# A change to a kernel

A Trainium2 kernel in raw Bass. Each change is traced through the code before it is run; then its result is given, and at the end why.

## The inputs

The reference program's inputs, by name, type and shape:

~~~text
L0_attn_x: float32 [4, 1024, 128]
L0_attn_Wq: float32 [128, 128]
L0_attn_bq: float32 [128]
L0_attn_Wk: float32 [128, 128]
L0_attn_bk: float32 [128]
L0_attn_Wv: float32 [64, 128]
L0_attn_bv: float32 [64]
L0_attn_Wqv: float32 [512, 128]
L0_attn_bqv: float32 [512]
L0_attn_Ws: float32 [1, 40]
L0_attn_bs: float32 [1]
L0_attn_Wf: float32 [128, 128]
L0_attn_bf: float32 [128]
L0_attn_Wr1: float32 [256, 128]
L0_attn_br1: float32 [256]
L0_attn_Wr2: float32 [128, 256]
L0_attn_br2: float32 [128]
L0_attn_g1: float32 [128]
L0_attn_b1: float32 [128]
L0_attn_g2: float32 [128]
L0_attn_b2: float32 [128]
L0_ffn_W1: float32 [512, 128]
L0_ffn_b1: float32 [512]
L0_ffn_W2: float32 [128, 512]
L0_ffn_b2: float32 [128]
~~~

## The kernel

This version passes the check below. Parts that the changes do not touch are left out, as marked.

~~~python
import numpy as np
import concourse.bass as bass
from concourse import mybir
from contextlib import ExitStack
FP32 = mybir.dt.float32
BF16 = mybir.dt.bfloat16
ALU = mybir.AluOpType
ACT = mybir.ActivationFunctionType
AX = mybir.AxisListType
ds = bass.ds
BATCH, SEQ, DIM = 4, 1024, 128
HEADS, HD, R, QK = 16, 8, 8, 32
HIDDEN, FF = 2 * DIM, 4 * DIM
P = 128
TB = SEQ // P
TILES = BATCH * TB
U = BATCH * HEADS
SLOTS = 4
GROUPS = U // SLOTS
GPB = HEADS // SLOTS
VW = R * HD
# ... lines 22 to 38 left out
def spread(ap, n):
    return ap.unsqueeze(2).to_broadcast([ap.shape[0], ap.shape[1], n])
def again(ap, n):
    return ap.unsqueeze(1).to_broadcast([ap.shape[0], n, ap.shape[1]])
class Resident:
    def __init__(self, nc, ctx):
        def sb(name, shape, dtype=FP32):
            return ctx.enter_context(nc.sbuf_tensor(name, shape, dtype))
# ... lines 47 to 49 left out
        self.qs = sb("qs_all", [P, TILES, HEADS])
# ... lines 51 to 66 left out
    def load(self, sp, u, b, slot):
        sp.dma_start(self.k_op[slot][0:PROD_ROWS, :], self.k_parts[ds(u, 1)].rearrange("u c d s -> u (c d) s")
                     .to_broadcast([PARTS, PARTS * HD, SEQ])).then_inc(self.operands_in[slot], DMA)
        for m in range(PARTS):
            sp.dma_start(self.q_op[slot][m * PARTS * HD:(m + 1) * PARTS * HD, :],
                         self.q_parts[m, ds(u, 1)].to_broadcast([PARTS, HD, SEQ])).then_inc(self.operands_in[slot], DMA)
        sp.dma_start(self.v_op[slot][:, :, :], self.v[:, ds(b * TB, TB), :]).then_inc(self.operands_in[slot], DMA)
class Projections:
    def __init__(self, nc, ctx, res, name, ring, turned, qk, v):
        def sb(what, shape, dtype=FP32):
            return [ctx.enter_context(nc.sbuf_tensor(f"{name}_{what}{r}", shape, dtype)) for r in range(ring)]
        self.banks = len(turned)
        def sem(what):
            return ctx.enter_context(nc.semaphore(f"{name}_{what}"))
        self.nc, self.res, self.ring = nc, res, ring
# ... lines 82 to 85 left out
        self.shift = sb("shift", [P, 2, PAIR])
# ... lines 87 to 96 left out
        self.part_ready = [sem(f"part{c}_ready") for c in range(PARTS)]
        self.rest_ready, self.biased = sem("rest_ready"), sem("biased")
        self.stored = sem("stored")
        self.stood = sem("stood")
# ... lines 101 to 108 left out
    def stats(self, dve, n, tile, which):
        src = (self.res.x, self.res.y)[which]
        if which == 1:
            dve.wait_ge(self.y_ready, n + 1).then_inc(self.stood, 1)
        for c in range(PAIR):
            last = self.nc.vector.bn_stats(self.stats_buf[self.at(n)][:, which, c, :],
                                           src[:, ds(tile + c, 1), :].rearrange("p t d -> p (t d)"))
        last.then_inc(self.stats_done, 1)
    def moments(self, dve, n, which):
        dve.wait_ge(self.stats_done, 2 * n + which + 1).then_inc(self.stood, 1)
# ... lines 119 to 123 left out
        for c in range(PAIR):
            mean, var = m[:, which, c, 0:1], m[:, which, c, 1:2]
            self.nc.vector.tensor_scalar(mean, mean, -1.0, None, ALU.mult)
            last = self.nc.vector.tensor_scalar(var, var, EPS, None, ALU.add)
        last.then_inc(self.var_ready, 1)
    def normalize(self, act, n, tile, which):
        res, a = self.res, self.at(n)
        if which == 1:
            self.wait_left(act, self.z_turned, n)
        act.wait_ge(self.rstd_ready, 2 * n + which + 1).then_inc(self.stood, 1)
        for c in range(PAIR):
            src = (res.x, res.y)[which][:, ds(tile + c, 1), :].rearrange("p t d -> p (t d)")
            dst = (res.y[:, ds(tile + c, 1), :].rearrange("p t d -> p (t d)") if which == 0
                   else self.z[a][:, c, :])
            last = self.nc.scalar.activation(dst, src, ACT.Identity, bias=self.shift[a][:, which, c:c + 1],
                                             scale=self.rstd[a][:, which, c:c + 1])
        last.then_inc((self.y_ready, self.z_ready)[which], 1)
    def take_values(self, dve, n, tile):
        dve.wait_ge(self.v_done, n + 1)
        tiles = self.v_bank[self.bank_at(n)][:, 0:PAIR_COLS].rearrange("p (c w) -> p c w", w=P)
        self.nc.vector.tensor_tensor(self.res.v[:, ds(tile, PAIR), :], tiles[:, :, 0:VW],
                                     again(self.res.rows[:, R_BV:R_BV + VW], PAIR), ALU.add)
        self.nc.vector.tensor_tensor(self.res.qs[:, ds(tile, PAIR), :], tiles[:, :, VW:VW + HEADS],
                                     again(self.res.qs_bias[:, :], PAIR), ALU.add).then_inc(self.v_ready, 1)
    def rest(self, engine, n, c):
# ... lines 149 to 152 left out
        engine.tensor_tensor(dst, self.full[a][:, :, :], self.parts[a][:, 2 - c, :, :], ALU.subtract).then_inc(done, 1)
    def rstd_of(self, pool, n, which):
        pool.wait_ge(self.var_ready, 2 * n + which + 1)
        a, done = self.at(n), 2 * n + which + 1
        m, rstd, shift = self.moment[a], self.rstd[a][:, which, :], self.shift[a][:, which, :]
# ... lines 158 to 160 left out
        pool.tensor_tensor(shift, m[:, which, :, 0], rstd, ALU.mult).then_inc(self.rstd_ready, 1)
    def add_biases(self, pool, n, tile):
        res = self.res
        pool.wait_ge(self.z_ready, n + 1).then_inc(self.stood, 1)
        for all_, row in ((res.y, R_BF), (res.x, R_BR2)):
            t = all_[:, ds(tile, PAIR), :]
            pool.tensor_tensor(t, t, again(res.rows[:, row:row + DIM], PAIR), ALU.add).then_inc(self.biased, 1)
# ... lines 168 to 204 left out
    def part(self, act, n, c):
# ... lines 206 to 212 left out
    def store(self, queue, n, pair, q, k, stored):
        queue.wait_ge(self.part_ready[2], n + 1)
        heads, cols = ds(pair // (TB // PAIR) * HEADS, HEADS), ds(pair % (TB // PAIR) * PAIR_COLS, PAIR_COLS)
# ... lines 216 to 220 left out
            queue.dma_start(self.res.k_parts[heads, c, :, cols], parts[:, c, 1, :]).then_inc(stored, DMA)
class Mixing:
    def __init__(self, nc, ctx, res):
        def sb(name, shape, dtype=FP32):
            return ctx.enter_context(nc.sbuf_tensor(name, shape, dtype))
        def sem(name):
            return ctx.enter_context(nc.semaphore(name))
        self.nc, self.res = nc, res
        self.mix_in = sb("mix_in", [P, 2, TB, SLOTS, VW])
        self.product = sb("product", [P, TB * SLOTS, R, HD])
        self.den = sb("den", [P, TB, SLOTS])
        self.rden = sb("rden", [P, TB, SLOTS])
        self.logit = sb("logit", [P, TB * SLOTS, R])
        self.top = sb("top", [P, TB * SLOTS])
        self.total = sb("total", [P, TB * SLOTS])
        self.turn_bank = None
        self.mix_in_ready, self.den_turned = sem("mix_in_ready"), sem("den_turned")
        self.den_ready, self.rden_ready = sem("den_ready"), sem("rden_ready")
        self.logit_product, self.logit_sum, self.logit_scaled, self.logit_ready = (
            sem("logit_product"), sem("logit_sum"), sem("logit_scaled"), sem("logit_ready"))
        self.top_ready, self.logit_shifted, self.mix_exp = sem("top_ready"), sem("logit_shifted"), sem("mix_exp")
        self.total_ready, self.rtotal_ready, self.norm_ready, self.weight_ready = (
            sem("total_ready"), sem("rtotal_ready"), sem("norm_ready"), sem("weight_ready"))
        self.mixed, self.att_done = sem("mixed"), sem("att_done")
        self.stood = sem("stood_pool")
    def step(self, dve, G, b, g, what, first=0, end=TB):
        part = slice(first * SLOTS, end * SLOTS)
        flat = lambda x: x[:, :, :].rearrange("p e s -> p (e s)")
        if what == "denominators":
            dve.wait_ge(self.den_turned, G + 1)
            sums = self.turn_bank[:, :].rearrange("p (e k s) -> p e s k", k=2, s=32)[:, :, 0:SLOTS, :]
            self.nc.vector.tensor_reduce(self.den[:, :, :], sums, AX.X, ALU.add).then_inc(self.den_ready, 1)
            dve.wait_ge(self.den_ready, G + 1)
            self.nc.vector.reciprocal(flat(self.rden), flat(self.den)).then_inc(self.rden_ready, 1)
        elif what == "logit sums":
# ... lines 256 to 280 stand in the diff
                                         ALU.add).then_inc(self.total_ready, 1)
        elif what == "normalizers":
            dve.wait_ge(self.total_ready, G + 1)
            self.nc.vector.reciprocal(self.total[:, :], self.total[:, :]).then_inc(self.rtotal_ready, 1)
# ... lines 285 to 294 stand in the diff
                self.res.att[:, ds(b * TB + first, end - first), ds(g * SLOTS * HD, SLOTS * HD)]
                .rearrange("p e (s d) -> p e s d", d=HD),
# ... lines 297 to 302 stand in the diff
        pool.wait_ge(self.mix_in_ready, SLOTS * G + SLOTS)
        pool.wait_ge(self.att_done, G + 1).then_inc(self.stood, 1)
        pool.tensor_tensor(
            self.product[:, :, :, :].rearrange("p m r d -> p (m r) d"), self.values_of(G),
            again(self.res.rows[:, R_WS + QK:R_WS + QK + HD], TB * SLOTS * R),
            ALU.mult).then_inc(self.logit_product, 1)
    def mix(self, pool, G):
        pool.wait_ge(self.weight_ready, G + 1).then_inc(self.stood, 1)
        pool.tensor_tensor(
            self.product[:, :, :, :].rearrange("p m r d -> p (m r) d"), self.values_of(G),
            spread(self.logit[:, :, :].rearrange("p m r -> p (m r)"), HD),
            ALU.mult).then_inc(self.mixed, 1)
    def exps(self, act, G):
        act.wait_ge(self.logit_shifted, G + 1)
        self.nc.scalar.activation(self.logit[:, :, :], self.logit[:, :, :], ACT.Exp).then_inc(self.mix_exp, 1)
class FeedForwardWeights:
    def __init__(self, nc, ctx, res):
        def sb(name, shape, dtype=FP32):
            return ctx.enter_context(nc.sbuf_tensor(name, shape, dtype))
        def sem(name):
            return ctx.enter_context(nc.semaphore(name))
        self.nc, self.res = nc, res
        self.wr1_n, self.wr2_n = sb("wr1_n", [P, HIDDEN // P, DIM]), sb("wr2_n", [P, HIDDEN])
        self.w1_n, self.w2_n = sb("w1_n", [P, FF // P, DIM]), sb("w2_n", [P, FF])
        self.wr1T, self.wr2T = sb("wr1T", [P, HIDDEN]), sb("wr2T", [P, HIDDEN])
        self.w1T, self.w2T = sb("w1T", [P, FF]), sb("w2T", [P, FF])
        self.ones = sb("ff_ones", [P, P])
        self.absum = sb("absum", [P, 2])
        self.scale = sb("scale", [P, 2, 2])
        self.above, self.below = sb("above", [P, FF]), sb("below", [P, FF])
        self.loaded, self.turned, self.copied = sem("ff_loaded"), sem("ff_turned"), sem("ff_copied")
        self.absum_ready, self.absum_total = sem("absum_ready"), sem("absum_total")
        self.scale_ready, self.tern_step = sem("scale_ready"), sem("tern_step")
    def load(self, sp, a):
        for dst, src in ((self.w1_n[:, :, :], a["W1"].rearrange("(k p) d -> p k d", p=P)),
# ... lines 338 to 366 left out
    def sum_rows(self, dve):
        dve.wait_ge(self.copied, 2)
        for n, w in enumerate((self.w1T, self.w2T)):
            self.nc.vector.tensor_reduce(self.absum[:, n:n + 1], w[:, :], AX.X, ALU.add,
# ... lines 371 to 375 left out
    def scales(self, dve, bank):
        dve.wait_ge(self.absum_total, 1)
        v, scale = self.nc.vector, self.scale
        v.tensor_scalar(scale[:, :, 0], bank[1][:, 0:2], 1.0 / (FF * DIM), 1e-8, ALU.mult,
                        ALU.max).then_inc(self.scale_ready, 1)
        dve.wait_ge(self.scale_ready, 1)
        v.tensor_scalar(scale[:, :, 1], scale[:, :, 0], -0.5, None, ALU.mult).then_inc(self.scale_ready, 1)
        dve.wait_ge(self.scale_ready, 2)
        v.tensor_scalar(scale[:, :, 0], scale[:, :, 0], 0.5, None, ALU.mult).then_inc(self.scale_ready, 1)
    def ternary(self, dve, n):
# ... lines 386 to 393 left out
        v.tensor_tensor(above, above, below, ALU.subtract).then_inc(done, 1)
        dve.wait_ge(done, 5 * n + 3)
        v.tensor_tensor(above, above, w, ALU.subtract).then_inc(done, 1)
        dve.wait_ge(done, 5 * n + 4)
        v.tensor_tensor(w, w, above, ALU.add).then_inc(done, 1)
def block_tiles(r, j):
    return r[:, ds(j * BLOCK_TILES, BLOCK_TILES), :]
def block_tile(r, j, c):
    return r[:, ds(j * BLOCK_TILES + c, 1), :].rearrange("p t d -> p (t d)")
# ... lines 403 to 408 left out
class BlockNorm:
    def __init__(self, nc, ctx, res, name, src):
        def sb(what, shape):
            return ctx.enter_context(nc.sbuf_tensor(f"{name}_{what}", shape, FP32))
        def sem(what):
            return ctx.enter_context(nc.semaphore(f"{name}_{what}"))
        self.nc, self.res, self.src = nc, res, src
# ... lines 416 to 421 left out
        self.stood = sem("stood")
    def moments(self, dve, j):
# ... lines 424 to 427 left out
        dve.wait_ge(self.stats_ready, j + 1).then_inc(self.stood, 1)
# ... lines 429 to 432 left out
        v.tensor_scalar(self.moment[:, :, 1], self.moment[:, :, 1], EPS, None, ALU.add).then_inc(self.var_ready, 1)
# ... lines 434 to 437 left out
    def normalize(self, dve, j):
# ... lines 439 to 441 left out
        for c in range(BLOCK_TILES):
            last = self.nc.vector.tensor_scalar(self.normed[:, c, :], block_tile(self.src, j, c),
                                                self.moment[:, c, 0:1], self.rstd[:, c:c + 1],
                                                ALU.subtract, ALU.mult)
# ... lines 446 to 449 left out
class AttentionOutput:
    def __init__(self, nc, ctx, res, mix):
        def sem(name):
            return ctx.enter_context(nc.semaphore(name))
        self.nc, self.res, self.mix = nc, res, mix
# ... lines 455 to 458 left out
        self.projected, self.x2_ready, self.stood = sem("projected"), sem("x2_ready"), sem("ff_stood")
    def copy(self, act, j):
        if not isinstance(j, int) or j > 0:
            act.wait_ge(self.turned, j).then_inc(self.stood, 1)
        if not isinstance(j, int):
            act.wait_ge(self.mix.att_done, GROUPS + (j + SEQ // HALF) // BLOCKS).then_inc(self.stood, 1)
# ... lines 465 to 477 left out
    def add(self, dve, j, bank):
        dve.wait_ge(self.projected, j + 1)
        y = block_tiles(self.res.y, j)
        self.nc.vector.tensor_tensor(y, split(bank), y, ALU.add).then_inc(self.x2_ready, 1)
        dve.wait_ge(self.x2_ready, j + 1).then_inc(self.stood, 1)
        self.norm.moments(dve, j)
def prepare(nc, res, a):
    ctx = ExitStack()
    with ctx:
        def sb(name, shape, dtype=FP32):
            return ctx.enter_context(nc.sbuf_tensor(name, shape, dtype))
        def sem(name):
            return ctx.enter_context(nc.semaphore(name))
# ... lines 491 to 498 left out
        bank = [ctx.enter_context(nc.psum_tensor(f"prep{n}", [P, HALF], FP32)) for n in range(8)]
        project = Projections(nc, ctx, res, "first", PAIRS_BEFORE, turned=bank[0:2], qk=bank[2:4], v=bank[4:6])
# ... lines 501 to 516 left out
        weights = [(wq_n[:, :], a["Wq"]), (wk_n[:, :], a["Wk"]), (wv_n[:, :], a["Wv"]),
                   (wqv_n[:, :, :], a["Wqv"].rearrange("(k p) d -> p k d", p=P))]
        for at, name, n in ((C_BQ, "bq", 1), (C_BK, "bk", 1), (C_G1, "g1", 1), (C_B1, "b1", 1),
                            (C_G2, "g2", 1), (C_B2, "b2", 1), (C_BR1, "br1", HIDDEN // P),
                            (C_FB1, "fb1", FF // P), (C_BQV, "bqv", QK * HEADS // P)):
            weights.append((cols_n[at:at + n, :], a[name].rearrange("(n p) -> n p", p=P)))
        for n in range(P // QK):
            weights.append((ws_col[n * QK:(n + 1) * QK, :], a["Ws"][0, 0:QK].rearrange("(p n) -> p n", n=1)))
# ... lines 525 to 530 left out
        def _(sp):
# ... lines 532 to 537 left out
            for dst, src in weights[0::2]:
# ... lines 539 to 581 left out
        def _(act):
            for dst, src in weights[1::2]:
# ... lines 584 to 593 left out
            for n in range(PAIRS_BEFORE + 1):
                if n + 1 < PAIRS_BEFORE:
                    project.take_turned(act, n + 1)
                if n < PAIRS_BEFORE:
                    for m in range(2):
                        project.take_qk(act, n, m)
                    project.part(act, n, 0)
                if n > 0:
                    project.part(act, n - 1, 1)
# ... lines 603 to 606 left out
        def _(pe):
            pe.wait_ge(ident_ready, 4)
            pe.wait_ge(weights_in, DMA * len(weights))
# ... lines 610 to 638 left out
        def _(dve):
            dve.memset(ones[:, :], 1.0)
            dve.memset(res.proj[:, VW + HEADS:P], 0.0).then_inc(proj_ready, 1)
            def moments(n, which):
# ... lines 643 to 655 left out
                part = moment[:, cuts[n]:cuts[n + 1], 1]
                nc.vector.tensor_scalar(part, part, EPS, None, ALU.add).then_inc(var_ready, 1)
            def normalize(n, which):
                dve.wait_ge(rstd_ready, 2 * which + n + 1)
                for t in range(cuts[n], cuts[n + 1]):
                    dst = res.y[:, t, :] if which == 0 else project.z[t // PAIR][:, t % PAIR, :]
                    last = nc.vector.tensor_scalar(dst, (res.x, res.y)[which][:, t, :], moment[:, t, 0:1],
                                                   rstd[:, t:t + 1], ALU.subtract, ALU.mult)
# ... lines 664 to 673 left out
            dve.wait_ge(weights_in, DMA * len(weights))
            dve.wait_ge(ident_ready, 4)
            nc.vector.tensor_scalar(sel[:, :], sel[:, :], ws_col[:, 0:1], None, ALU.mult).then_inc(sel_ready, 1)
# ... lines 677 to 679 left out
            for k in range(QK * HEADS // P):
                last = nc.vector.tensor_scalar(sel_b[:, k * SLOTS:(k + 1) * SLOTS], sel[:, :],
                                               res.colsT[:, C_BQV + k:C_BQV + k + 1], None, ALU.mult)
            last.then_inc(selb_ready, 1)
            dve.wait_ge(ws_summed, 1)
            nc.vector.tensor_scalar(res.proj[:, VW:VW + HEADS], bank[5][:, 0:HEADS], QK ** -0.5, None,
                                    ALU.mult).then_inc(proj_ready, 1)
# ... lines 687 to 689 left out
            nc.vector.tensor_scalar(res.qs_bias[:, :], bank[7][:, 128:128 + HEADS], QK ** -0.5,
                                    res.rows[:, R_BS:R_BS + 1], ALU.mult, ALU.add).then_inc(qsb_ready, 1)
# ... lines 692 to 697 left out
def attention(nc, res, mix, joined, ffw, a):
    ctx = ExitStack()
    with ctx:
        def sb(name, shape, dtype=FP32):
            return ctx.enter_context(nc.sbuf_tensor(name, shape, dtype))
        def pb(name, shape):
            return ctx.enter_context(nc.psum_tensor(name, shape, FP32))
        def sem(name):
            return ctx.enter_context(nc.semaphore(name))
# ... lines 707 to 732 left out
        mix_in, mix_in_ready, att_done = mix.mix_in, mix.mix_in_ready, mix.att_done
        mix.turn_bank = turn_bank
# ... lines 735 to 737 left out
        def _(sp):
# ... lines 739 to 742 left out
            def group(G, first, last, along):
                for s in range(SLOTS):
                    u = G * SLOTS + s
                    if s == 1 and not first and not last:
                        sp.wait_ge(project.stored, STORES * DMA * (G if along else PAIRS_ALONG))
                        sp.wait_ge(project.v_ready, G if along else PAIRS_ALONG)
                    if not (last and s >= 1):
                        if not (first and s == 0):
                            sp.wait_ge(pv_done, TB * u)
                        nxt = G if s < 1 else G + 1
                        res.load(sp, nxt * SLOTS + (s + 3) % SLOTS, nxt // GPB, (s + 3) % SLOTS)
# ... lines 754 to 768 left out
        def _(pe):
# ... lines 770 to 800 left out
            def denominators(u, slot):
# ... lines 802 to 816 left out
            def turn_den(G):
# ... lines 818 to 821 left out
                last.then_inc(mix.den_turned, 1)
            def group(G, first, last, along):
                for s in range(SLOTS):
                    u = G * SLOTS + s
                    before = not (first and s == 0)
                    ahead = not (last and s >= 2)
                    Gv, sv, sp_ = (G if s < 2 else G + 1), (s + 2) % SLOTS, (s - 1) % SLOTS
                    for t in range(TB):
# ... lines 830 to 836 left out
                        if t > 0:
                            if t == 1 and not (first and s < 2):
                                pe.wait_ge(mix_in_ready, u - 1)
                            values(u, s, t - 1)
                        elif before:
                            values(u - 1, sp_, TB - 1)
                        if t == 2 and not (last and s == SLOTS - 1):
                            if s == 1 and not first:
                                pe.wait_ge(mix.den_ready, G)
# ... lines 846 to 848 left out
                        if t == 6 and before:
                            if s == 1 and not first:
                                pe.wait_ge(denT_ready, G)
                            denominators(u - 1, sp_)
                            turn_out(u - 1, sp_ % 2)
                        if t == 0 and s == 1 and not first:
# ... lines 855 to 896 left out
            denominators(U - 1, SLOTS - 1)
            turn_den(GROUPS - 1)
        @block.scalar
        def _(act):
            def take_out(u, parity):
                act.wait_ge(pv_done, TB * u + TB)
                nc.scalar.activation(outT[parity][:, :], out_bank[parity][:, :], ACT.Copy).then_inc(outT_ready, 1)
            def take_turned(u, G, slot):
                act.wait_ge(out_turned, u + 1)
                nc.scalar.activation(mix_in[:, ds(G % 2, 1), :, slot, :].rearrange("p g e w -> p (g e) w"),
                                     out_bank[slot % 2][:, :].rearrange("p (e w) -> p e w", w=VW),
                                     ACT.Copy).then_inc(mix_in_ready, 1)
            def take_den(G):
                act.wait_ge(den_done, SLOTS * G + SLOTS)
                nc.scalar.activation(denT[:, :], den_bank[:, :], ACT.Copy).then_inc(denT_ready, 1)
            def take_rows(w, parity, slot_before, G_before):
                act.wait_ge(max_turned, w + 1)
                if slot_before is not None:
                    act.wait_ge(max_in[slot_before], DMA * (G_before + 1))
                nc.scalar.activation(max_rows[parity][:, :], turn_bank[0:MAX_PARTS * TB, 0:P],
                                     ACT.Copy).then_inc(max_rows_ready, 1)
            def group(G, first, last, along):
                for s in range(SLOTS):
                    u = G * SLOTS + s
                    before = not (first and s == 0)
                    for t in range(TB):
                        for h in range(2):
                            if h == 0 and before:
                                act.wait_ge(pv_done, TB * u - TB + t + 1)
                                act.wait_ge(pair_done, TB // 2 * u - TB // 2 + t // 2 + 1)
                            act.wait_ge(col_scored, 2 * TB * u + 2 * t + h + 1)
                            nc.scalar.activation(prob[:, t, h * HALF:(h + 1) * HALF], col_bank[h][:, :],
                                                 ACT.Exp).then_inc(exp_done, 1)
                        if t == 2 and not (last and s == SLOTS - 1):
                            sent = s >= 1 or not first
                            take_rows(u + 1, (s + 1) % 2, (s - 1) % SLOTS if sent else None, G if s >= 1 else G - 1)
                        if t == 1 and before:
                            take_out(u - 1, (s - 1) % 2)
                        if t == 7 and before:
                            if s == 1 and not first:
                                act.wait_ge(att_done, G)
# ... lines 938 to 944 stand in the diff
                        if along and (s, t) == (1, 2):
                            project.normalize(act, G, (G + PAIRS_BEFORE) * PAIR, 1)
                        if along and (s, t) == (1, 7):
                            project.take_turned(act, G)
                        if last and (s, t) == (2, 1):
                            ffw.take_ternary(act, row_bank)
                        if last and (s, t) == (2, 6):
                            ffw.take_relu(act, row_bank)
                        if last and (s, t) == (3, 2):
                            joined.copy(act, 0)
                        if last and (s, t) == (3, 4):
                            joined.take(act, 0, row_bank[1])
                        if along and (s, t) == (2, 5):
                            for m in range(2):
                                project.take_qk(act, G, m)
                        if along and (s, t) == (3, 0):
                            project.part(act, G, 0)
                        if along and (s, t) == (3, 4):
                            project.part(act, G, 1)
            take_rows(0, 0, None, 0)
            group(0, True, False, True)
            with act.Fori(1, PAIRS_ALONG) as G:
                group(G, False, False, True)
            with act.Fori(PAIRS_ALONG, GROUPS - 1) as G:
                group(G, False, False, False)
            group(GROUPS - 1, False, True, False)
            take_out(U - 1, 1)
            take_turned(U - 1, GROUPS - 1, SLOTS - 1)
            take_den(GROUPS - 1)
        @block.vector
        def _(dve):
            def row_max(v, parity, t, h):
                dve.wait_ge(row_scored, 2 * TB * v + 2 * t + h + 1)
                nc.vector.tensor_reduce(rowmax[:, parity, t, h:h + 1], row_bank[h][:, :], AX.X,
                                        ALU.max).then_inc(max_done, 1)
            def split_max(w, parity, step):
                reduce = nc.vector.tensor_reduce
                high, low = max_part(parity, 0), max_part(parity, 1)
                if step == 0:
                    dve.wait_ge(max_done, 2 * TB * w + 2 * TB)
                    reduce(high, rowmax[:, parity, :, :], AX.X, ALU.max)
                    reduce(pieces[:, :, 0], rowmax[:, parity, :, :], AX.X, ALU.max).then_inc(high_ready, 1)
                elif step == 1:
                    dve.wait_ge(high_ready, w + 1)
                    reduce(pieces[:, :, 1], high.unsqueeze(2), AX.X, ALU.max, negate=True).then_inc(pieces_ready, 1)
                else:
                    dve.wait_ge(pieces_ready, w + 1)
                    with nc.allow_low_precision(reason="the low part of a maximum is stored in bfloat16"):
                        reduce(low, pieces[:, :, :], AX.X, ALU.add).then_inc(max_split, 1)
            PLAN = {
# ... lines 995 to 1011 stand in the diff
                    u = G * SLOTS + s
                    before = not (first and s == 0)
                    ahead = not (last and s >= 2)
                    for t in range(TB):
                        for h in range(2):
                            if ahead:
                                row_max(u + 2, s % 2, t, h)
                            if 2 * t + h < 3 and not (last and s == SLOTS - 1):
                                split_max(u + 1, (s + 1) % 2, 2 * t + h)
                        if not first:
                            for step in PLAN.get((s, t), ()):
                                mix.step(dve, G - 1, (G - 1) // GPB, (G - 1) % GPB, *step)
                        if last and (s, t) == (2, 2):
                            ffw.sum_rows(dve)
                        if last and (s, t) == (2, 5):
                            ffw.scales(dve, row_bank)
                        if last and (s, t) in ((2, 6), (2, 7)):
                            ffw.ternary(dve, t - 6)
                        if last and (s, t) == (3, 7):
                            joined.add(dve, 0, row_bank[0])
                        if along:
                            tile = (G + PAIRS_BEFORE) * PAIR
                            if (s, t) == (0, 0):
                                project.stats(dve, G, tile, 0)
                            elif (s, t) == (0, 1):
                                project.moments(dve, G, 0)
                            elif (s, t) == (0, 5):
                                project.stats(dve, G, tile, 1)
                            elif (s, t) == (0, 6):
                                project.moments(dve, G, 1)
                            elif (s, t) == (3, 0):
                                project.take_values(dve, G, tile)
            dve.memset(ffw.ones[:, :], 1.0)
            dve.sem_inc(att_done, 1)
            dve.memset(max_parts[:, :, :], 0.0)
            dve.memset(onehot[:, :, :], 0.0).then_inc(onehot_set, 1)
            dve.wait_ge(onehot_set, 1)
            for s in range(SLOTS):
                last = dve.memset(onehot[:, s, s:s + 1], 1.0)
            last.then_inc(onehot_set, 1)
            for v in range(2):
                for t in range(TB):
                    for h in range(2):
                        row_max(v, v, t, h)
                if v == 0:
                    for step in range(3):
                        split_max(0, 0, step)
            group(0, True, False, True)
            with dve.Fori(1, PAIRS_ALONG) as G:
                group(G, False, False, True)
            with dve.Fori(PAIRS_ALONG, GROUPS - 1) as G:
                group(G, False, False, False)
            group(GROUPS - 1, False, True, False)
            joined.norm.normalize(dve, 0)
            mix.step(dve, GROUPS - 1, BATCH - 1, GPB - 1, "denominators")
        @block.gpsimd
        def _(pool):
            def pairs(u, slot, k, known_free):
                pool.wait_ge(exp_done, 2 * TB * u + 4 * k + 4)
                if not known_free:
                    if k % 2 == 0:
                        pool.wait_ge(den_done, u - 1)
                    else:
                        pool.wait_ge(quad_in[k // 2], DMA * u)
                dst = quad[:, slot % 2, k // 2, :] if k % 2 == 0 else addend[:, k // 2, :]
                pool.tensor_tensor(dst, prob[:, 2 * k, :], prob[:, 2 * k + 1, :], ALU.add).then_inc(pair_done, 1)
            def quads(u, slot, k):
                pool.wait_ge(pair_done, TB // 2 * u + 2 * k + 2).then_inc(mix.stood, 1)
                pool.dma_start(quad[:, slot % 2, k, :], addend[:, k, :], accum_op=ALU.add).then_inc(quad_in[k], DMA)
            def group(G, first, along):
                for s in range(SLOTS):
# ... lines 1083 to 1094 stand in the diff
                            project.rstd_of(pool, G, 1)
                        if along and s == 1 and k == 2:
                            project.add_biases(pool, G, (G + PAIRS_BEFORE) * PAIR)
                        if along and s == 3 and k in (0, 2):
                            project.rest(pool, G, k // 2)
            for all_, row in ((res.y, R_BF), (res.x, R_BR2)):
                t = all_[:, 0:PAIR * PAIRS_BEFORE, :]
                pool.tensor_tensor(t, t, again(res.rows[:, row:row + DIM], PAIR * PAIRS_BEFORE), ALU.add)
            group(0, True, True)
            with pool.Fori(1, PAIRS_ALONG) as G:
                group(G, False, True)
            with pool.Fori(PAIRS_ALONG, GROUPS) as G:
                group(G, False, False)
            joined.norm.root(pool, 0)
def feed_forward(nc, res, mix, joined, ffw, out):
    ctx = ExitStack()
    with ctx:
        def sb(name, shape, dtype=FP32):
            return ctx.enter_context(nc.sbuf_tensor(name, shape, dtype))
        def sem(name):
            return ctx.enter_context(nc.semaphore(name))
        T, N = BLOCK_TILES, BLOCKS
        HT, FT = HIDDEN // P, FF // P
        LAG = 3
        G = GROUPS - 1
        norm2, norm3 = joined.norm, BlockNorm(nc, ctx, res, "norm3", res.x)
        onT, hT = sb("onT", [P, HALF]), sb("hT", [P, HT, HALF])
        x3nT, gT = sb("x3nT", [P, HALF]), sb("gT", [P, FT, HALF])
        y_out = sb("y_out", [P, T, DIM])
        psum = lambda name: ctx.enter_context(nc.psum_tensor(name, [P, HALF], FP32))
        turn_bank, turn2_bank = psum("ff_turn_bank"), psum("ff_turn2_bank")
        mid_bank, down_bank = psum("mid_bank"), psum("down_bank")
        wide = [psum(f"wide{n}") for n in range(FT)]
        hidden_done, reduced, up_done, down_done = (sem("hidden_done"), sem("reduced"), sem("up_done"),
                                                    sem("down_done"))
# ... lines 1130 to 1132 left out
        y_ready, y_stored = sem("y_ready"), sem("y_stored")
        stood = sem("fed_stood")
        block = ctx.enter_context(nc.Block())
        def live(j):
            return not isinstance(j, int) or 0 <= j < N
        def steps(engine, step, extra=None):
            for k in range(1, LAG + 1):
                step(k)
                if extra:
                    extra(k)
            with engine.Fori(LAG + 1, N) as k:
                step(k)
            for k in range(N, N + LAG):
                step(k)
        @block.sync
        def _(sp):
            rows = out.rearrange("b (t p) d -> (b t) p d", p=P)
            def step(k):
                if live(k - 3):
                    sp.wait_ge(y_ready, k - 2)
                    sp.dma_start(rows[ds((k - 3) * T, T)].rearrange("t p d -> p t d"),
                                 y_out[:, :, :]).then_inc(y_stored, DMA)
            steps(sp, step)
            sp.wait_ge(y_stored, DMA * N)
        @block.gpsimd
        def _(pool):
            def add_fb2(j):
                pool.wait_ge(norm3.ready, j + 1).then_inc(stood, 1)
                x = block_tiles(res.x, j)
                pool.tensor_tensor(x, x, again(res.rows[:, R_FB2:R_FB2 + DIM], T), ALU.add).then_inc(fb2_added, 1)
            def step(k):
                if live(k - 2):
                    norm3.root(pool, k - 2)
                if live(k):
                    norm2.root(pool, k)
# ... lines 1168 to 1176 stand in the diff
            def up(j):
                for f in range(FT):
                    if f == 0:
                        pe.wait_ge(x3nT_ready, j + 1)
                    nc.tensor.matmul(wide[f][:, :], ffw.w1T[:, f * P:(f + 1) * P], x3nT[:, :],
                                     start=True, stop=True).then_inc(up_done, 1)
            def down(j):
                pe.wait_ge(gelu_done, FT * j + FT)
                if not isinstance(j, int) or j > 0:
                    pe.wait_ge(y_ready, j)
                for c in range(T):
                    for f in range(FT):
                        last = nc.tensor.matmul(down_bank[:, c * P:(c + 1) * P], gT[:, f, c * P:(c + 1) * P],
                                                ffw.w2T[:, f * P:(f + 1) * P], start=(f == 0), stop=(f == FT - 1))
                last.then_inc(down_done, 1)
            def hidden(j):
                pe.wait_ge(onT_ready, j + 1)
                for f in range(HT):
                    nc.tensor.matmul(wide[f][:, :], ffw.wr1T[:, f * P:(f + 1) * P], onT[:, :],
                                     start=True, stop=True).then_inc(hidden_done, 1)
            def reduce(j):
                pe.wait_ge(hT_ready, HT * j + HT)
                if live(j + 1):
                    pe.wait_ge(joined.x2_ready, j + 2)
                for c in range(T):
                    for f in range(HT):
                        last = nc.tensor.matmul(mid_bank[:, c * P:(c + 1) * P], hT[:, f, c * P:(c + 1) * P],
                                                ffw.wr2T[:, f * P:(f + 1) * P], start=(f == 0), stop=(f == HT - 1))
                last.then_inc(reduced, 1)
            def step(k):
                if live(k - 3):
                    up(k - 3)
                if live(k):
                    if not isinstance(k, int) or k > 2:
                        pe.wait_ge(x3nT_ready, k - 2)
# ... lines 1212 to 1228 left out
        def _(act):
# ... lines 1230 to 1239 left out
            def step(k):
                if live(k):
                    joined.copy(act, k)
                if live(k - 3):
                    gelu(k - 3)
                if live(k):
                    joined.take(act, k, turn_bank)
                if live(k - 1):
                    act.wait_ge(norm2.turned, k)
                    nc.scalar.activation(onT[:, :], turn2_bank[:, :], ACT.Identity,
                                         bias=res.colsT[:, C_B2:C_B2 + 1],
                                         scale=res.colsT[:, C_G2:C_G2 + 1]).then_inc(onT_ready, 1)
                    relu(k - 1)
                if live(k - 2):
                    act.wait_ge(norm3.turned, k - 1)
                    nc.scalar.activation(x3nT[:, :], turn_bank[:, :], ACT.Copy).then_inc(x3nT_ready, 1)
            def extra(k):
                if k == 2:
                    mix.exps(act, G)
            steps(act, step, extra)
        @block.vector
        def _(dve):
            def fed(j):
                dve.wait_ge(reduced, j + 1)
                x, y = block_tiles(res.x, j), block_tiles(res.y, j)
                nc.vector.tensor_tensor(y, split(mid_bank), y, ALU.add).then_inc(x3_part, 1)
                dve.wait_ge(x3_part, j + 1)
                nc.vector.tensor_tensor(x, x, y, ALU.add).then_inc(x3_ready, 1)
                dve.wait_ge(x3_ready, j + 1).then_inc(stood, 1)
                norm3.moments(dve, j)
            def result(j):
                dve.wait_ge(down_done, j + 1)
                dve.wait_ge(fb2_added, j + 1)
                if not isinstance(j, int) or j > 0:
                    dve.wait_ge(y_stored, DMA * j)
# ... lines 1275 to 1284 stand in the diff
                    for what in MIXING.get((k, place), ()):
                        mix.step(dve, G, BATCH - 1, GPB - 1, what)
            def step(k):
                if live(k - 2):
                    fed(k - 2)
                    mixing(k, 3)
                    norm3.normalize(dve, k - 2)
                if live(k):
                    joined.add(dve, k, mid_bank)
                    mixing(k, 2)
                if live(k - 3):
                    result(k - 3)
                if live(k):
                    norm2.normalize(dve, k)
                mixing(k, "end")
            steps(dve, step)
def build(nc, args, out):
    ctx = ExitStack()
    with ctx:
        res = Resident(nc, ctx)
        prepare(nc, res, args)
        mix = Mixing(nc, ctx, res)
        ffw = FeedForwardWeights(nc, ctx, res)
        joined = AttentionOutput(nc, ctx, res, mix)
        attention(nc, res, mix, joined, ffw, args)
        feed_forward(nc, res, mix, joined, ffw, out)
_NAMES = {
    "L0_attn_x": "x", "L0_attn_Wq": "Wq", "L0_attn_bq": "bq", "L0_attn_Wk": "Wk", "L0_attn_bk": "bk",
    "L0_attn_Wv": "Wv", "L0_attn_bv": "bv", "L0_attn_Wqv": "Wqv", "L0_attn_bqv": "bqv", "L0_attn_Ws": "Ws",
    "L0_attn_bs": "bs", "L0_attn_Wf": "Wf", "L0_attn_bf": "bf", "L0_attn_Wr1": "Wr1", "L0_attn_br1": "br1",
    "L0_attn_Wr2": "Wr2", "L0_attn_br2": "br2", "L0_attn_g1": "g1", "L0_attn_b1": "b1", "L0_attn_g2": "g2",
    "L0_attn_b2": "b2", "L0_ffn_W1": "W1", "L0_ffn_b1": "fb1", "L0_ffn_W2": "W2", "L0_ffn_b2": "fb2",
}
def kernel(**inputs):
    import numpy as _np
# ... lines 1320 to 1328 left out
    out = nc.dram_tensor("out", (BATCH, SEQ, DIM), _mybir.dt.float32, kind="ExternalOutput").ap()
# ... lines 1330 to 1332 left out
~~~

## The check

Each version is built for the chip and then run in the instruction-level simulator with its race detector on. The run must end, and the outputs must be finite and agree with the reference within bounds. A version can fail by a data race, a semaphore race, a deadlock, NaN or inf, wrong values, a read of memory that it has not written, or a refusal by the build. The simulator fills memory that was never written with NaN and refuses most reads of bytes that still belong to an earlier tile. The race detector takes semaphore waits and drains, with what follows from them, as order. Queue order serves between TensorE's matmuls and transposes, except in the row-tile case below; on another engine it does not order a compute instruction's write after an earlier compute instruction's read, whatever the distance. It also counts as data races, when nothing orders them, two engines on one PSUM bank and 32-partition quadrant, reads included; two matmuls from different row tiles of one tiling mode into one bank and quadrant; and two Pool instructions in which different Q7 cores both read or both write the same 16 partitions, the cores being counted from each operand's start partition. A wait on an engine's compute instruction covers its earlier compute instructions. Most reads of SBUF or PSUM bytes last written under another tensor's name are refused, padding included.

## Change 1, to the kernel above

~~~diff
--- before.py
+++ after.py
@@ -256,25 +256,9 @@
             dve.wait_ge(self.logit_product, G + 1)
             self.nc.vector.tensor_reduce(self.logit[:, part, :], self.product[:, part, :, :], AX.X,
                                          ALU.add).then_inc(self.logit_sum, end - first)
-        elif what == "logits over denominators":
-            dve.wait_ge(self.logit_sum, TB * G + TB)
-            dve.wait_ge(self.rden_ready, G + 1)
-            self.nc.vector.tensor_tensor(self.logit[:, :, :], self.logit[:, :, :], spread(flat(self.rden), R),
-                                    ALU.mult).then_inc(self.logit_scaled, 1)
-        elif what == "query part":
-            dve.wait_ge(self.logit_scaled, G + 1)
-            self.nc.vector.tensor_tensor(
-                self.logit[:, :, :].rearrange("p (e s) r -> p e s r", s=SLOTS),
-                self.logit[:, :, :].rearrange("p (e s) r -> p e s r", s=SLOTS),
-                self.res.qs[:, ds(b * TB, TB), ds(g * SLOTS, SLOTS)].unsqueeze(3)
-                .to_broadcast([P, TB, SLOTS, R]), ALU.add).then_inc(self.logit_ready, 1)
         elif what == "maxima":
             dve.wait_ge(self.logit_ready, G + 1)
             self.nc.vector.tensor_reduce(self.top[:, :], self.logit[:, :, :], AX.X, ALU.max).then_inc(self.top_ready, 1)
-        elif what == "shift":
-            dve.wait_ge(self.top_ready, G + 1)
-            self.nc.vector.tensor_tensor(self.logit[:, :, :], self.logit[:, :, :], spread(self.top[:, :], R),
-                                    ALU.subtract).then_inc(self.logit_shifted, 1)
         elif what == "totals":
             dve.wait_ge(self.mix_exp, G + 1)
             self.nc.vector.tensor_reduce(self.total[:, :], self.logit[:, :, :], AX.X,
@@ -285,10 +269,6 @@
             dve.wait_ge(self.rtotal_ready, G + 1)
             self.nc.vector.tensor_tensor(self.total[:, :], self.total[:, :], flat(self.rden),
                                          ALU.mult).then_inc(self.norm_ready, 1)
-        elif what == "weights":
-            dve.wait_ge(self.norm_ready, G + 1)
-            self.nc.vector.tensor_tensor(self.logit[:, :, :], self.logit[:, :, :], spread(self.total[:, :], R),
-                                    ALU.mult).then_inc(self.weight_ready, 1)
         elif what == "output":
             dve.wait_ge(self.mixed, G + 1)
             last = self.nc.vector.tensor_reduce(
@@ -297,6 +277,26 @@
                 self.product[:, part, :, :].rearrange("p (e s) r d -> p e s d r", s=SLOTS), AX.X, ALU.add)
             if end == TB:
                 last.then_inc(self.att_done, 1)
+    def logits(self, pool, G, b, g):
+        flat = lambda x: x[:, :, :].rearrange("p e s -> p (e s)")
+        pool.wait_ge(self.logit_sum, TB * G + TB)
+        pool.wait_ge(self.rden_ready, G + 1).then_inc(self.stood, 1)
+        pool.tensor_tensor(self.logit[:, :, :], self.logit[:, :, :], spread(flat(self.rden), R),
+                           ALU.mult).then_inc(self.logit_scaled, 1)
+        pool.wait_ge(self.logit_scaled, G + 1).then_inc(self.stood, 1)
+        pool.tensor_tensor(
+            self.logit[:, :, :].rearrange("p (e s) r -> p e s r", s=SLOTS),
+            self.logit[:, :, :].rearrange("p (e s) r -> p e s r", s=SLOTS),
+            self.res.qs[:, ds(b * TB, TB), ds(g * SLOTS, SLOTS)].unsqueeze(3)
+            .to_broadcast([P, TB, SLOTS, R]), ALU.add).then_inc(self.logit_ready, 1)
+    def shift(self, pool, G):
+        pool.wait_ge(self.top_ready, G + 1).then_inc(self.stood, 1)
+        pool.tensor_tensor(self.logit[:, :, :], self.logit[:, :, :], spread(self.top[:, :], R),
+                           ALU.subtract).then_inc(self.logit_shifted, 1)
+    def weights(self, pool, G):
+        pool.wait_ge(self.norm_ready, G + 1).then_inc(self.stood, 1)
+        pool.tensor_tensor(self.logit[:, :, :], self.logit[:, :, :], spread(self.total[:, :], R),
+                           ALU.mult).then_inc(self.weight_ready, 1)
     def values_of(self, G):
         return self.mix_in[:, ds(G % 2, 1), :, :, :].rearrange("p g e s (r d) -> p (g e s r) d", d=HD)
     def logit_products(self, pool, G):
@@ -938,7 +938,7 @@
                             take_turned(u - 1, G if s > 0 else G - 1, (s - 1) % SLOTS)
                         if t == 7 and s == 0 and not first:
                             take_den(G - 1)
-                        if t == 5 and s == 2 and not first:
+                        if t == 7 and s == 2 and not first:
                             mix.exps(act, G - 1)
                         if along and (s, t) == (0, 4):
                             project.normalize(act, G, (G + PAIRS_BEFORE) * PAIR, 0)
@@ -995,17 +995,13 @@
                 (1, 1): [("denominators",)],
                 (1, 4): [("logit sums", 0, 1)],
                 (1, 5): [("logit sums", 1, 2)],
-                (1, 6): [("logit sums", 2, 5)],
-                (1, 7): [("logit sums", 5, 8)],
-                (2, 2): [("logits over denominators",), ("query part",)],
+                (1, 6): [("logit sums", 2, 6)],
+                (1, 7): [("logit sums", 6, 8)],
                 (2, 3): [("maxima",)],
-                (2, 4): [("shift",)],
-                (2, 6): [("totals",), ("normalizers",)],
-                (3, 0): [("weights",)],
-                (3, 4): [("output", 0, 1)],
-                (3, 5): [("output", 1, 3)],
-                (3, 6): [("output", 3, 5)],
-                (3, 7): [("output", 5, 8)],
+                (3, 0): [("totals",), ("normalizers",)],
+                (3, 5): [("output", 0, 2)],
+                (3, 6): [("output", 2, 6)],
+                (3, 7): [("output", 6, 8)],
             }
             def group(G, first, last, along):
                 for s in range(SLOTS):
@@ -1083,12 +1079,17 @@
                     u = G * SLOTS + s
                     if s == 1 and not first:
                         mix.logit_products(pool, G - 1)
+                    if s == 2 and not first:
+                        mix.logits(pool, G - 1, (G - 1) // GPB, (G - 1) % GPB)
                     if s == 3 and not first:
+                        mix.weights(pool, G - 1)
                         mix.mix(pool, G - 1)
                     for k in range(TB // 2):
                         pairs(u, s, k, first and (s == 0 or (s == 1 and k % 2 == 0)))
                         if k % 2 == 1:
                             quads(u, s, k // 2)
+                        if k == 1 and s == 2 and not first:
+                            mix.shift(pool, G - 1)
                         if along and s == 0 and k == 0:
                             project.rstd_of(pool, G, 0)
                         if along and s == 0 and k == 2:
@@ -1168,9 +1169,13 @@
                 if live(k - 2):
                     add_fb2(k - 2)
             def extra(k):
+                if k == 2:
+                    mix.shift(pool, G)
                 if k == 3:
+                    mix.weights(pool, G)
                     mix.mix(pool, G)
             mix.logit_products(pool, G)
+            mix.logits(pool, G, BATCH - 1, GPB - 1)
             steps(pool, step, extra)
         @block.tensor
         def _(pe):
@@ -1275,10 +1280,8 @@
                 nc.vector.tensor_tensor(y_out[:, :, :], split(down_bank), block_tiles(res.x, j),
                                         ALU.add).then_inc(y_ready, 1)
             MIXING = {(1, "end"): ["logit sums"],
-                      (2, 3): ["logits over denominators", "query part"],
-                      (2, 2): ["maxima", "shift"],
+                      (2, 2): ["maxima"],
                       (3, 3): ["totals", "normalizers"],
-                      (3, 2): ["weights"],
                       (3, "end"): ["output"]}
             def mixing(k, place):
                 if isinstance(k, int):
~~~

### Trace

1. The hunks in order.
- `Mixing.step` loses "logits over denominators", "query part", "shift" and "weights". These touched `logit`, `rden`, `res.qs`, `top`, `total` and incremented semaphores `logit_scaled`, `logit_ready`, `logit_shifted`, `weight_ready`.
- New methods `logits`, `shift` and `weights` issue the same operations on Pool, with `stood` increments on waits.
- ACT `mix.exps` moves from (s,t)=(2,5) to (2,7).
- `PLAN` on DVE drops the moved steps. Logit sums split 1, 1, 4, 2; totals and normalizers go to (3,0); output splits 2, 4, 2 from (3,5).
- Pool's `group` calls `logits` at the head of s=2, `shift` after k=1 of s=2, and `weights` before `mix` at s=3.
- Feed-forward Pool calls `mix.logits(pool, G, ...)` before `steps`; `extra` gains `shift` at k=2 and `weights` at k=3.
- Feed-forward `MIXING` loses the moved entries.

2. Names and operands. Does a new method shadow a buffer? The printed constructor of `Mixing` sets no attribute `logits`, `shift` or `weights`; the `shift` buffer belongs to `Projections`. All operands are SBUF fp32, and the Trainium skill's PSUM page forbids GpSimd only PSUM. `turn_bank`, the PSUM operand, stays in the DVE step "denominators". The operands are legal.

3. Counts. The slices 0:1, 1:2, 2:6, 6:8 add 1+1+4+2 = 8 to `logit_sum`, which is TB. `logits` waits for `TB * G + TB`: 8 for G=0, 64 for G=7, 128 for G=15. Output slices 0:2, 2:6, 6:8 cover 0..8, and only the last increments `att_done`. The counts agree.

4. `logit` ordering in attention.
- `logits` waits on DVE's `logit_sum`, multiplies, waits on `logit_scaled`, then adds `qs`. That own-engine wait is needed, since the GPSIMD page of the Trainium skill says consecutive Pool instructions do not form a barrier between cores.
- DVE maxima waits on `logit_ready`; Pool `shift` waits on `top_ready`; ACT `exps` waits on `logit_shifted`; totals waits on `mix_exp`; `weights` waits on `norm_ready`; `mix` waits on `weight_ready`.
- The next group's logit sums write `logit` after `logit_product`, a Pool increment later than `mix`.

Every write has a preceding wait that covers its readers.

5. Do `rden`, `top`, `total` and `qs` now race across engines?
- The next `rden` write follows DVE's wait on `logit_ready`, issued after Pool's read of `rden`.
- The next `top` write waits on a later `logit_ready`, and the next `total` write waits on `mix_exp`, which descends from a later Pool `shift`.
- `normalizers` reads `rden`; its `rden_ready` wait left DVE, but Pool made it before `logit_ready`, on which DVE waited.
- `qs` is written by DVE's `take_values`, in `prepare` or at (3,0) of earlier groups, before the logit sums that Pool waited for.

Those reads are covered.

6. `product`: `mix` overwrites what logit sums read. Pool's `weights` waits on `norm_ready`, a DVE increment after all logit sums, and `mix` follows through `weight_ready`. Covered.

7. Can attention's order of waits close a cycle? Take a middle group G=5.
- Pool at the head of s=2 waits for DVE (1,7). By then Pool has issued all pairs of s=1, and DVE up to (1,7) asks nothing of Pool's s=2.
- `shift` at k=1 needs DVE (2,3) and exps through t=3; ACT reaches (2,7) without it.
- DVE (3,0) needs `mix_exp` from (2,7); Pool's s=3 head needs DVE (3,0); output at (3,5) needs `mixed`.

In group 0, `not first` skips these calls; in group 15 they act on group 14. Some PE lines are left out, but no cycle appears in the printed waits.

8. Feed-forward, Pool queue. The order is `mix.logit_products(pool, G)`, then `mix.logits(pool, G, BATCH - 1, GPB - 1)`, then `steps(pool, step, extra)`. With G=15, `logits` stands at `pool.wait_ge(self.logit_sum, TB * G + TB)`, value 128. After attention, groups 0..14 have given 15*8 = 120. The missing 8 must come from DVE in this block.

9. Feed-forward, DVE queue. `MIXING` holds `(1, "end"): ["logit sums"]`. In DVE's `step(1)`: `live(-1)` is false, so no `fed`; `live(1)` runs `joined.add(dve, 1, mid_bank)`, which ends in `moments(dve, 1)`; `live(-2)` is false; then `norm2.normalize(dve, 1)`; and only then `mixing(k, "end")`. So the 8 increments come after normalize(1).

10. What does normalize(1) need? It reads `self.rstd[:, c:c + 1]`. `norm2` is `joined.norm`, and the printed calls of its `root` are `joined.norm.root(pool, 0)` at the end of attention and `norm2.root(pool, k)` in Pool's `step`. Root 0 precedes this block; root 1 is in Pool's `step(1)`. The wait inside `normalize` falls in left-out lines 439 to 441. Yet `rstd` has one copy per norm and is made on Pool from the moments of block 1, whose `var_ready` comes from `joined.add(dve, 1, ...)`. DVE therefore has to wait for root 1 to be ordered at all in the version that passes.

11. Is the meeting a cycle? Pool stands in `logits` for `logit_sum` 128 and so has not reached `step(1)`, where root 1 lies. DVE stands in normalize(1) for root 1 and so has not reached logit sums, which would bring 120 to 128. Each queue issues in order, and no other engine increments `logit_sum`. Before the change Pool ran only `logit_products` ahead of `steps`, and the logit arithmetic was on DVE at (2,3), after `step(1)`; the edge from Pool back to DVE is new. The cycle holds on every schedule.

12. Remaining places. `shift` in `extra(2)` waits on maxima at (2,2) of DVE's step 2, and `weights` in `extra(3)` waits on normalizers at (3,3). ACT's `mix.exps` stays at k=2. All lie beyond the stall in step 11 and cannot be met first.

13. Weighing. Orders on `logit`, `rden`, `top`, `total`, `qs` and `product` are closed by waits, and the counts agree. The certain fault is the wait in `mix.logits` placed ahead of `steps` on Pool, against a DVE queue whose logit sums follow normalize(1). The only unseen element is the wait on root 1, which the passing version's data flow requires. The forecast is a hang at the start of the feed-forward block.

Verdict before the run: it deadlocks (chance of passing: 4 in 100).

### Result

The version deadlocked.

~~~text
DeadlockException: Deadlock detected!
simulate(): machine quiescent with 18 timeline(s) still parked — deadlock:
  Core 0: DVE waits for PL, PL waits for DVE.
  The program has branches, so an instruction said to be still to come may never run.
  Core 0: DVE is stuck at I-7463 (EventSemaphore, just before kernel.py:443): norm2_rstd_ready (Sem181) is 1 and must be >= 2. PL I-6950
~~~

## Trying a fix

Step 11 found this fault. `norm2_rstd_ready` at 1 and required to be 2 is normalize(1) on DVE waiting for root 1, which stands in Pool's `step(1)`. The message's PL part is cut after I-6950, so Pool's wait on `logit_sum` comes from the trace.

~~~diff
--- before.py
+++ after.py
@@ -1170,4 +1170,6 @@
                     add_fb2(k - 2)
             def extra(k):
+                if k == 1:
+                    mix.logits(pool, G, BATCH - 1, GPB - 1)
                 if k == 2:
                     mix.shift(pool, G)
@@ -1176,5 +1178,4 @@
                     mix.mix(pool, G)
             mix.logit_products(pool, G)
-            mix.logits(pool, G, BATCH - 1, GPB - 1)
             steps(pool, step, extra)
         @block.tensor
~~~

Pool issues root 1 before it waits for `logit_sum` 128, so DVE can finish normalize(1) and issue the sums. `logits` then precedes maxima at (2, 2), `shift` precedes `exps`, and `weights` follows the normalizers at (3, 3), so no new cycle appears. No count or space changes. The remaining risk is a race or a wait in the left-out lines that the hang hid. Chance of passing: 88 in 100.

The patched version passed the check.

The run confirms that with `logits` behind `step(1)` the block ends and the outputs agree; the patched version was not run on a chip. The patch cures the fault and keeps the logit arithmetic on Pool. It gives up only the place of `logits` ahead of `steps`. Another place to mend is DVE's: "logit sums" under `(1, 2)`, after `joined.add` and before `norm2.normalize`; this rests on the printed lines, since part of PE's `step` is left out, and was not run.

## Why change 1 failed

The rule comes from the code: each queue meets its waits in order, so two queues hang when each one's increment stands behind its own blocked wait. Before the change DVE itself waited for its logit sums, after them in its own queue, so Pool's root 1 waited for none of them. The Trainium skill's page on hangs lists an unsatisfiable set of semaphore waits as a cause, so a chip would hang too (not run).

The trace in hindsight. The forecast was right, and by the true cause. Steps 8 to 11 decided it, and they hold.

Step 4 gives a wrong reason for the wait on `logit_scaled`. The hazard between cores needs a core to read partitions that another core wrote, and here both instructions work on all 128 partitions from partition 0, so each core reads back its own. The wait is still needed for the check, since the race detector takes waits and drains as order and the add reads what the multiply wrote. This does not touch the verdict.

Step 10 inferred the wait inside `normalize` from the data flow, since its lines are left out; the message settled it. Step 7's finding of no cycle in attention covered printed waits only. The stall came in the feed-forward block, and the patched version passed with the same attention hunks, so that doubt is settled for the simulator. The orders closed in steps 4 to 6 also stand in the patched version.

To carry over. When work with a semaphore wait moves to another engine's queue, check what later on that queue the producer of the awaited increments needs first, in particular a call placed ahead of a pipelined loop whose first step feeds that producer.
